# A change to a kernel

A Trainium2 kernel in Tile. Each change is traced through the code before it is run; then its result is given, and at the end why.

## The inputs

From the reference program:

~~~python
kernel_name = 'mk_gnn_resnorm_d1_gnn_128_55a191'
def setup_inputs(seed: int = 0):
    np.random.seed(seed)
    _w = jnp.asarray
    def _rec_inputs():
        import jax
        import jax.numpy as jnp
        _gk = jax.random.key(seed)
        x = -1.785e-05 + 0.08841 * jax.random.normal(jax.random.fold_in(_gk, 1), (50000, 128), jnp.float32)
        _s = jax.random.randint(jax.random.fold_in(_gk, 2), (400000,), 0, 50000, jnp.int32)
        _d = jax.random.randint(jax.random.fold_in(_gk, 3), (400000,), 0, 50000, jnp.int32)
        _loop = jnp.arange(50000, dtype=jnp.int32)
        src = jnp.concatenate([_s, _d, _loop])
        dst = jnp.concatenate([_d, _s, _loop])
        _o = jnp.argsort(dst, stable=True)
        src = src[_o]
        dst = dst[_o]
        edge_type_16 = jax.random.randint(jax.random.fold_in(_gk, 12), (850000,), 0, 16, jnp.int32)
        return x, src, dst, edge_type_16
    x, src, dst, edge_type_16 = _rec_inputs()
    def _L0_gnn_setup():
        import jax, jax.numpy as jnp
        import numpy as np
        N_ENT = 50000
        N_REL = 16
        N_BASES = 8
        H_DIM = 128
        N_EDGES = 800000
        def _rgcn_layer(h, src, dst, rel, basis, w_comp, loop_w, bias):
            W = jnp.einsum('rb,bio->rio', w_comp, basis)
            seg = dst.astype(jnp.int32) * N_REL + rel.astype(jnp.int32)
            agg = jax.ops.segment_sum(h[src], seg, num_segments=N_ENT * N_REL)
            agg = agg.reshape(N_ENT, N_REL, -1)
            msg = jnp.einsum('nri,rio->no', agg, W)
            out = msg + h @ loop_w + bias
            return jax.nn.relu(out)
        key = jax.random.key(seed)
        ks = jax.random.split(key, 12)
        s = 1.0 / np.sqrt(H_DIM)
        inp = {'entity_emb': jax.random.normal(ks[0], (N_ENT, H_DIM), jnp.float32) * s, 'basis1': jax.random.normal(ks[1], (N_BASES, H_DIM, H_DIM), jnp.float32) * s, 'w_comp1': jax.random.normal(ks[2], (N_REL, N_BASES), jnp.float32) * (1.0 / np.sqrt(N_BASES)), 'loop_w1': jax.random.normal(ks[3], (H_DIM, H_DIM), jnp.float32) * s, 'bias1': jnp.zeros((H_DIM,), jnp.float32), 'basis2': jax.random.normal(ks[4], (N_BASES, H_DIM, H_DIM), jnp.float32) * s, 'w_comp2': jax.random.normal(ks[5], (N_REL, N_BASES), jnp.float32) * (1.0 / np.sqrt(N_BASES)), 'loop_w2': jax.random.normal(ks[6], (H_DIM, H_DIM), jnp.float32) * s, 'bias2': jnp.zeros((H_DIM,), jnp.float32), 'src': jax.random.randint(ks[7], (N_EDGES,), 0, N_ENT, jnp.int32), 'dst': jax.random.randint(ks[8], (N_EDGES,), 0, N_ENT, jnp.int32), 'rel_type': jax.random.randint(ks[9], (N_EDGES,), 0, N_REL, jnp.int32)}
        return inp
    _L0_gnn_all = _L0_gnn_setup()
    _L0_gnn_in = {k: v for k, v in _L0_gnn_all.items() if k in ('basis1', 'w_comp1', 'loop_w1', 'bias1', 'basis2', 'w_comp2', 'loop_w2', 'bias2', )}
    del _L0_gnn_all
    return {
        "x": x,
        "src": src,
        "dst": dst,
        "edge_type_16": edge_type_16,
        "L0_gnn_basis1": _L0_gnn_in["basis1"],
        "L0_gnn_w_comp1": _L0_gnn_in["w_comp1"],
        "L0_gnn_loop_w1": _L0_gnn_in["loop_w1"],
        "L0_gnn_bias1": _L0_gnn_in["bias1"],
        "L0_gnn_basis2": _L0_gnn_in["basis2"],
        "L0_gnn_w_comp2": _L0_gnn_in["w_comp2"],
        "L0_gnn_loop_w2": _L0_gnn_in["loop_w2"],
        "L0_gnn_bias2": _L0_gnn_in["bias2"],
    }
~~~

## The kernel

This version passes the check below. Parts that the changes do not touch are left out, as marked.

~~~python
from contextlib import ExitStack
import concourse.bass as bass
import concourse.tile as tile
from concourse import mybir
from concourse._compat import with_exitstack
from concourse.bass import ds
F32 = mybir.dt.float32
I32 = mybir.dt.int32
BF16 = mybir.dt.bfloat16
U8 = mybir.dt.uint8
U16 = mybir.dt.uint16
AF = mybir.ActivationFunctionType
OP = mybir.AluOpType
AX = mybir.AxisListType
PSUM = bass.MemoryType.PSUM
DRAM = bass.MemoryType.DRAM
P = 128
EPR = 850000
ROW = 10
WN = 12
K = P // WN
S = K * WN
RUN = 672
HALF = K // 2
LIVE = HALF * P
BITS = 6
LK = 64
LBITS = 10
FETCH = 2
AT = 8
PER = 5
Q = AT // 2
# ... lines 33 to 39 stand in the diff
LAG = BATCH + 2
EPS = 1e-5
def divisor(n, most):
    return max(d for d in range(1, most + 1) if n % d == 0)
@with_exitstack
def tile_rgcn_resnorm(
    ctx: ExitStack,
    tc: tile.TileContext,
    x: bass.AP,
    edges: bass.AP,
    row_last: bass.AP,
    basis1: bass.AP,
    w_comp1: bass.AP,
    loop_w1: bass.AP,
    bias1: bass.AP,
    basis2: bass.AP,
    w_comp2: bass.AP,
    loop_w2: bass.AP,
    bias2: bass.AP,
    out: bass.AP,
):
    nc = tc.nc
    N, D = x.shape
    NR, NB = w_comp1.shape
    E = edges.shape[1] // 3
    R, M = -(-E // RUN), E - N
    C = -(-M // (K * P))
    NG = -(-R // P)
    GN, NGR = J * P, -(-N // (J * P))
    T = P // NR // 2
    ROWS = list(range(0, 2 * C, P)) if 2 * C <= P else [0, *range(P - 8, 2 * C, P)]
    NP = NG * P * LIVE
    def needed(j):
        end = min(2 * C, ROWS[j + 1] if j + 1 < len(ROWS) else 2 * C) * LIVE
        return min(NG - 1, -(-(end + LIVE) * E // (M * RUN * P)) - 1) if j else 0
    assert D == P and N >= P and edges.shape[0] == 1 and AT * NR == P and PER * NB * WN <= BANK and AT * PER * NB == WEIGHTS and PER == HALF and S <= P and C >= 4 and M > 0 and N % C == 0 and N % J == 0 and J * D == BANK and C % BATCH == 1 and C > 4 * BATCH and RUN - LK // 2 == LIVE and 2 * C <= NG * P and N <= 1 << 16 and E % ROW == 0
    full, rest = divmod(N, P)
    U = divisor(full, 15)
    assert E < 1 << 24 and 2 * N < 1 << 24
# ... lines 79 to 85 stand in the diff
    ps_c = ctx.enter_context(tc.tile_pool(name="ps_c", bufs=1, space=PSUM))
    col = consts.tile([P, P], F32, name="col")
    nc.gpsimd.iota(col, pattern=[[1, P]], base=0, channel_multiplier=0, allow_small_or_imprecise_dtypes=True)
    part = consts.tile([P, 1], F32, name="part")
    nc.gpsimd.iota(part, pattern=[[0, 1]], base=0, channel_multiplier=1, allow_small_or_imprecise_dtypes=True)
    ident = consts.tile([P, P], F32, name="ident")
    nc.vector.tensor_scalar(ident, col, part, None, op0=OP.is_equal)
# ... lines 93 to 116 stand in the diff
            bs = consts.tile([P, NB, D], F32, name=f"basis{n}")
            nc.scalar.dma_start(bs, basis.rearrange("b i o -> i b o"))
            BASIS.append(bs)
            wc = consts.tile([P, NR, NB], F32, name=f"comp{n}")
            nc.scalar.dma_start(
                wc, bass.AP(tensor=w_comp.tensor, offset=w_comp.offset, ap=[[0, P], [NB, NR], [1, NB]])
            )
            COMP.append(wc)
            lw = consts.tile([P, D], F32, name=f"loop{n}")
            nc.scalar.dma_start(lw, loop_w)
            LOOP.append(lw)
# ... lines 128 to 145 stand in the diff
    def gather(to, of, idx):
        return nc.gpsimd.indirect_dma_start(
            out=to, out_offset=None, in_=of, in_offset=bass.IndirectOffsetOnAxis(ap=idx, axis=0)
        )
    def turned(h, m, sb):
        tp = ps_o.tile([P, BANK], F32, name="po")
        nc.tensor.transpose(tp[:, :m], h, ident[:m, :m])
        hT = sb.tile([P, P], F32, name="hT")
        nc.scalar.copy(hT[:, :m], tp[:, :m])
        return hT[:, :m]
    def column(j, first, ap):
        return bass.AP(tensor=edges.tensor, offset=edges.offset + j * E + first, ap=ap)
# ... lines 158 to 163 stand in the diff
    nc.gpsimd.iota(col4, pattern=[[J, P]], base=0, channel_multiplier=0, allow_small_or_imprecise_dtypes=True)
    first_of = consts.tile([1, C], F32, name="first_of")
    apart_by = consts.tile([P, 1], F32, name="apart_by")
    bad = consts.tile([1, 1], I32, name="bad")
    squares = consts.tile([P, NG], F32, name="squares")
    odd = consts.tile([P, 1], F32, name="odd")
    picked = consts.tile([P, 5 * NG + len(ROWS) + 2], F32, name="picked")
    ones = consts.tile([P, P], F32, name="ones")
    place = consts.tile([P, RUN], F32, name="place")
    bit = fixed[:, WEIGHTS + WN :].bitcast(I32)
    spread = [consts.tile([HALF, S], F32, name=f"spread{h}") for h in range(2)]
    within = consts.tile([P, 1], F32, name="within")
    odd_i = consts.tile([P, 1], I32, name="odd_i")
    nc.gpsimd.iota(odd_i, pattern=[[0, 1]], base=0, channel_multiplier=1)
    nc.vector.tensor_scalar(odd_i, odd_i, 1, None, op0=OP.bitwise_and)
    nc.vector.tensor_copy(odd, odd_i)
    nc.vector.tensor_scalar(apart_by, odd, float(NP), None, op0=OP.mult)
    nc.vector.memset(ones, 1.0)
    nc.gpsimd.iota(place, pattern=[[1, RUN]], base=0, channel_multiplier=0, allow_small_or_imprecise_dtypes=True)
    nc.vector.memset(squares, 0.0)
    nc.vector.memset(picked, 0.0)
    def set_up(pool):
        for h in range(2):
            nc.gpsimd.iota(
                spread[h],
                pattern=[[1, S]],
                base=-h * HALF * WN,
                channel_multiplier=-WN,
                allow_small_or_imprecise_dtypes=True,
            )
            ahead = pool.tile([HALF, S], F32, name="ahead")
            nc.vector.tensor_scalar(ahead, spread[h], 0.0, None, op0=OP.is_ge)
            nc.vector.scalar_tensor_tensor(spread[h], spread[h], float(WN), ahead, op0=OP.is_lt, op1=OP.mult)
        later = pool.tile([HALF, 1], F32, name="later")
        nc.vector.tensor_scalar(later, part[:HALF], float(HALF), None, op0=OP.add)
        po = ps_o.tile([P, BANK], F32, name="po")
        nc.tensor.matmul(po[:S, :1], spread[0], part[:HALF], start=True, stop=False)
        nc.tensor.matmul(po[:S, :1], spread[1], later, start=False, stop=True)
        nc.vector.scalar_tensor_tensor(within[:S], po[:S, :1], float(-WN), part[:S], op0=OP.mult, op1=OP.add)
        yield
        none = pool.tile([P, NL // P], I32, name="none")
# ... lines 205 to 208 left out
    def read(j, to, first, step, length):
        whole = max(0, min(P, (E - length - first) // step + 1))
        at = j * E + first
        if whole:
            nc.sync.dma_start(
                to[:whole], bass.AP(tensor=edges.tensor, offset=edges.offset + at, ap=[[step, whole], [1, length]])
            )
        for row in range(whole, P):
            left = min(E - first - row * step, length)
            if left > 0:
                nc.sync.dma_start(
                    to[row : row + 1, :left],
                    bass.AP(tensor=edges.tensor, offset=edges.offset + at + row * step, ap=[[left, 1], [1, left]]),
                )
    def closed_up(word, low, last, bits, wanted=None):
        for b in range(bits):
            step = 1 << b
            end = last - step
            if wanted is not None:
# ... lines 228 to 235 left out
    def runs(g, pool, asked):
        r0 = g * P
        m = min(P, R - r0)
        word = pool.tile([P, RUN], I32, name="word")
        d_i = pool.tile([P, RUN + 1], I32, name="d_i")
        r_i = pool.tile([P, RUN], I32, name="r_i")
# ... lines 242 to 249 left out
        s_i = pool.tile([P, RUN], I32, name="s_i")
# ... lines 251 to 255 left out
        halves = word.bitcast(U16).rearrange("p (e h) -> p e h", h=2)
# ... lines 257 to 268 left out
        if ends:
            nc.vector.tensor_scalar(taken, part, float(m - 1), float(RUN), op0=OP.is_lt, op1=OP.mult)
            some = pool.tile([P, 1], F32, name="some")
# ... lines 272 to 279 left out
        nc.vector.scalar_tensor_tensor(to, part, float(RUN), first, op0=OP.mult, op1=OP.subtract)
# ... lines 281 to 294 left out
        both = pool.tile([P, LIVE], F32, name="both")
# ... lines 296 to 325 left out
        before = [ROWS[j + 1] for j in range(len(ROWS) - 1) if needed(j) < g]
# ... lines 327 to 334 left out
    def loops_of(g, pool, m, d_i, k_f, r_i, loop, loops, asked):
        word = pool.tile([P, RUN], I32, name="l_word")
        halves = word.bitcast(U16).rearrange("p (e h) -> p e h", h=2)
        nc.scalar.activation(halves[:, :, 0], r_i, AF.Identity, bias=1.0)
        nc.vector.tensor_tensor(k_f, place, k_f, op=OP.subtract)
        yield
        nc.vector.tensor_tensor(halves[:, :, 1], k_f, loop, op=OP.mult)
        yield
        yield from closed_up(word, 16, RUN, LBITS, LK)
        rel = pool.tile([P, LK], I32, name="l_rel")
        nc.vector.scalar_tensor_tensor(
            rel, col[:, :LK], loops, halves[:, :LK, 0], op0=OP.is_lt, op1=OP.mult
        )
        to = pool.tile([P, 1], I32, name="l_to")
        nc.vector.scalar_tensor_tensor(to, odd, float(NL), d_i[:, 0:1], op0=OP.mult, op1=OP.add)
        yield
        nc.vector.tensor_scalar(picked[0:1, 5 * g + 4 : 5 * g + 5], d_i[0:1, 0:1], float(asked()), None, op0=OP.is_ge)
        nc.gpsimd.indirect_dma_start(
            out=LREL,
            out_offset=bass.IndirectOffsetOnAxis(ap=to[:m], axis=0),
            in_=rel[:m],
# ... lines 356 to 358 left out
    def rows_of(j, pool):
        r0 = ROWS[j]
        m = (ROWS[j + 1] if j + 1 < len(ROWS) else 2 * C) - r0
        parts = [pool.tile([P, LIVE, 2], F32, name=name) for name in ("full", "parts")]
        for h in range(2):
            nc.sync.dma_start(
                parts[h][:m],
                FULL[h * NP + r0 * LIVE : h * NP + (r0 + m) * LIVE].rearrange("(p e) w -> p e w", e=LIVE),
# ... lines 367 to 369 left out
        srcf = pool.tile([P, LIVE], F32, name="both")
        nc.vector.tensor_tensor(srcf[:m], parts[0][:m, :, 0], parts[1][:m, :, 0], op=OP.add)
        node = pool.tile([P, RUN], I32, name="word")[:, :LIVE]
        nc.vector.tensor_tensor(node[:m], parts[0][:m, :, 1], parts[1][:m, :, 1], op=OP.add)
        halves = node.bitcast(U16).rearrange("p (e h) -> p e h", h=2)
        yield
        def put(of, to):
            at = to[:, r0 * HALF : (r0 + m) * HALF].rearrange("e (r k) -> e k r", k=HALF)
            for k0 in range(0, HALF, BANK // P):
                n = min(BANK // P, HALF - k0)
                tp = ps_a.tile([P, BANK], F32, name="pa")
                for k in range(n):
                    nc.tensor.transpose(
                        tp[:, k * P : k * P + m], of[:m, (k0 + k) * P : (k0 + k + 1) * P], ident[:m, :m]
                    )
                t = tp[:, : n * P].rearrange("e (k r) -> e k r", r=P)[:, :, :m]
                if to is src:
                    placed = nc.vector.tensor_scalar(at[:, k0 : k0 + n, :], t, float(N - 1), None, op0=OP.min)
                else:
                    placed = nc.scalar.copy(at[:, k0 : k0 + n, :], t)
            return placed
        placed = put(srcf, src)
        begin = pool.tile([P, HALF], F32, name="begin")
        tiles = halves[:m, :, 0].rearrange("p (k e) -> p k e", e=P)
        nc.vector.tensor_copy(begin[:m], tiles[:, :, 0])
        keyf = pool.tile([P, RUN], I32, name="l_word").bitcast(F32)[:, :LIVE]
        nc.vector.tensor_tensor(
            keyf[:m].rearrange("p (k e) -> p k e", e=P),
            tiles,
            begin[:m, :, None].to_broadcast([m, HALF, P]),
            op=OP.subtract,
        )
        if (r0 + m) * LIVE > M:
            last = pool.tile([P, 1], F32, name="last")
            nc.vector.tensor_scalar(
                last, part, -float(LIVE), float(M - 1 - r0 * LIVE), op0=OP.mult, op1=OP.add
            )
            beyond = pool.tile([P, LIVE], F32, name="real")
            nc.vector.tensor_scalar(
# ... lines 409 to 419 stand in the diff
        offs = pool.tile([HALF, P], F32, name="offs")
        nc.scalar.copy(offs[:, :m], po[:HALF, :m])
        c0, cs = r0 // 2, m // 2
        half = offs[:, :m].rearrange("k (c h) -> k c h", h=2)
        nc.vector.tensor_copy(first_of[:, c0 : c0 + cs], half[0:1, :, 0])
        yield
        po = ps_o.tile([P, BANK], F32, name="po")
        for h in range(2):
            nc.tensor.matmul(po[:S, :cs], spread[h], half[:, :, h], start=h == 0, stop=h == 1)
        at_i = pool.tile([P, P // 2], I32, name="at_i")
        nc.vector.tensor_scalar(at_i[:S, :cs], po[:S, :cs], within[:S], None, op0=OP.add)
        j_i = pool.tile([P, P // 2], I32, name="j_i")
        nc.vector.tensor_scalar(j_i[:S, :cs], at_i[:S, :cs], J - 1, None, op0=OP.bitwise_and)
        yield
        nc.vector.tensor_tensor(node4[:S, c0 : c0 + cs], at_i[:S, :cs], j_i[:S, :cs], op=OP.subtract)
        nc.vector.tensor_tensor(
            which[:S, c0 : c0 + cs, :],
            j_i[:S, :cs, None].to_broadcast([S, cs, J]),
            col[:S, None, :J].to_broadcast([S, cs, J]),
            op=OP.is_equal,
        )
        yield
        nc.vector.scalar_tensor_tensor(
            srcf[:m],
            keyf[:m],
            float(WN - 1),
            ones[:m, 0:1].to_broadcast([m, LIVE]),
            op0=OP.is_le,
            op1=OP.mult,
# ... lines 449 to 451 left out
    def count_up(pool):
        last = 5 * NG + len(ROWS)
        off = pool.tile([1, C], F32, name="off_all")
        even = pool.tile([1, C], F32, name="even")
        nc.gpsimd.iota(
            even,
            pattern=[[N // C, C]],
            base=0,
            channel_multiplier=0,
            allow_small_or_imprecise_dtypes=True,
        )
        nc.vector.tensor_tensor(off, first_of, even, op=OP.subtract)
        for i, (most, op) in enumerate(((-NEAR, OP.is_ge), (NEAR, OP.is_le))):
            nc.vector.scalar_tensor_tensor(
                even,
                off,
                float(most),
                ones[0:1, 0:1].to_broadcast([1, C]),
                op0=op,
                op1=OP.mult,
# ... lines 472 to 474 left out
        nc.vector.tensor_reduce(pick[:, 0:1], squares, AX.X, OP.add)
        nc.vector.tensor_reduce(pick[:, 1:2], picked, AX.X, OP.add)
        total = ps_o.tile([P, BANK], F32, name="po")
        nc.tensor.matmul(total[:1, :2], ones[:, 0:1], pick, start=True, stop=True)
        off = pool.tile([1, 2], F32, name="off2")
        nc.vector.tensor_scalar(off[:, 0:1], total[:1, 0:1], float(N), None, op0=OP.not_equal)
        nc.vector.tensor_scalar(
            off[:, 1:2], total[:1, 1:2], float(E + 2 * NG * (P + 1) + 2 * C), None, op0=OP.not_equal
        )
        nc.vector.tensor_tensor(bad, off[:, 0:1], off[:, 1:2], op=OP.max)
    def normed(t, k, m, to, sb):
# ... lines 486 to 496 left out
        nc.vector.scalar_tensor_tensor(nm[:m], mv[:m, :, 0], -1.0, rs[:m], op0=OP.mult, op1=OP.mult)
        yield
        for j in range(k):
            nc.scalar.activation(to[:, j, :], t[:, j, :], AF.Identity, bias=nm[:m, j : j + 1], scale=rs[:m, j : j + 1])
    def chunked():
        with (
            tc.tile_pool(name="pr", bufs=1) as pr,
            tc.tile_pool(name="hp", bufs=2) as hp,
            tc.tile_pool(name="sb", bufs=3) as sb,
        ):
            def ks(c):
                return min(K, -(-M // P) - c * K)
            ALONE = C - BATCH - 1
            def nodes(g):
                return min(GN, N - g * GN) // J
            def first(g):
                return max(0, -(-(g * GN - NEAR) // (N // C)) - 1)
            def final(g):
# ... lines 515 to 583 stand in the diff
                lw = lws[0]
                po = ps_o.tile([P, BANK], F32, name="po")
                for j in range(J):
                    nc.tensor.transpose(po[:, j * P : j * P + m], h[:m, j, :], ident[:m, :m])
                    if j % 2:
                        yield
                hT = sb.tile([P, J, P], F32, name="hT", bufs=2)
                nc.scalar.copy(hT[:, :, :m], po.rearrange("p (j e) -> p j e", j=J)[:, :, :m])
                hTs[g] = hT
                yield
                ls = sb.tile([P, J, D], F32, name="ls")
                lss[g] = ls
                few = BANK // D
                if g == 0:
                    nc.vector.tensor_copy(by[:, NB, :], BIAS[n])
                for j in range(J):
                    for b in range(0, NB, few):
                        hb = ps_o.tile([P, BANK], F32, name="po")
                        nc.tensor.matmul(
                            hb[:m],
                            hT[:, j, :m],
                            BASIS[n][:, b : b + few, :].rearrange("p b d -> p (b d)"),
# ... lines 606 to 608 left out
                        nc.vector.tensor_tensor(
                            by[:m, b : b + few, :],
                            hb[:m].rearrange("p (b d) -> p b d", d=D),
                            lw[:m, j, g % T, b : b + few, None].to_broadcast([m, few, D]),
                            op=OP.mult,
                        )
                        if b + few < NB:
                            yield
                    nc.vector.tensor_reduce(ls[:m, j, :], by[:m].rearrange("p b d -> p d b"), AX.X, OP.add)
                    yield
            def slots(c, k, aT, n):
                for _ in range(NB):
                    yield
                ps = ps_o.tile([P, BANK], F32, name="po")
                for b in range(NB):
                    nc.tensor.matmul(
                        ps[: k * WN, :D], aT[:, b, : k * WN], BASIS[n][:, b, :], start=b == 0, stop=b == NB - 1
                    )
                yield spread_out(c, ps[:, :D])
            def spread_out(c, of):
                k = ks(c) * WN
                st = sb.tile([P, J, D], F32, name="slots", bufs=BATCH)
                nc.vector.tensor_tensor(
                    st[:k],
                    of[:k, None, :].to_broadcast([k, J, D]),
                    which[:k, c, :, None].to_broadcast([k, J, D]),
                    op=OP.mult,
                )
                return st
            def slots_of_batch(c, aT, st, n):
                for _ in range(2):
                    yield
                ps = ps_o.tile([P, BANK], F32, name="po")
                for b in range(NB):
                    nc.tensor.matmul(
                        ps[:, : BATCH * S], BASIS[n][:, b, :], aT[:, b, :], start=b == 0, stop=b == NB - 1
                    )
                by_slot = sb.tile([P, BATCH * S], F32, name="by_slot", bufs=1)
                nc.scalar.copy(by_slot, ps[:, : BATCH * S])
                for _ in range(NB - 2):
                    yield
                po = ps_o.tile([P, BANK], F32, name="po")
                for q in range(BATCH):
                    nc.tensor.transpose(po[:S, q * P : (q + 1) * P], by_slot[:, q * S : (q + 1) * S], ident)
                    if q == 1:
                        yield
                for q in range(BATCH):
                    st[c + q] = spread_out(c + q, po[:, q * P : (q + 1) * P])
# ... lines 657 to 659 left out
            def masks_of(c):
                k, masks = ks(c) * WN, []
                for g in range(NGR):
                    if first(g) <= c <= final(g):
# ... lines 664 to 667 left out
                        masks.append((g, own[:k]))
                return masks
            def to_nodes(c, n):
                k, ended = ks(c) * WN, []
                of = st.pop(c)
                for g, own in masks.pop(c):
                    m = nodes(g)
                    if c == first(g):
                        sums[g] = ps_n.tile([P, BANK], F32, name="pn")
                        if n:
                            xw = xws[g] = sb.tile([P, J, D], F32, name="xw", bufs=2)
                            nc.sync.dma_start(xw[:m], of_group(x, g))
                    nc.tensor.matmul(
                        sums[g],
                        own,
                        of[:k].rearrange("s j d -> s (j d)"),
# ... lines 684 to 686 left out
                    if c == first(g):
                        hT = hTs.pop(g)
                        for j in range(J):
                            nc.tensor.matmul(
                                sums[g][:m, j * D : (j + 1) * D], hT[:, j, :m], LOOP[n], start=False, stop=False
                            )
                    if c == final(g):
                        ended.append(g)
                return ended
            def finish(g, n):
                m = nodes(g)
                ls = lss.pop(g)[:m]
                nc.vector.tensor_tensor(ls, sums.pop(g)[:m].rearrange("p (j d) -> p j d", j=J), ls, op=OP.add)
# ... lines 700 to 703 left out
                else:
                    nc.vector.scalar_tensor_tensor(ls, ls, 0.0, xws.pop(g)[:m], op0=OP.max, op1=OP.add)
                    yield
                    yield from normed(ls, J, m, ls, sb)
                    nc.sync.dma_start(of_group(out, g), ls)
                yield
            def done(steps):
                for _ in steps:
                    pass
            loaded, stored = [0], [1]
            rest_of_set_up = set_up(pr)
            next(rest_of_set_up)
            first_runs = runs(0, pr, lambda: 0)
            filled = next(first_runs)
            for _ in range(BITS + 2):
                next(first_runs)
            first_rows = rows_of(0, pr)
            next(first_rows)
            placed = next(first_rows)
# ... lines 723 to 726 left out
            done(rest_of_set_up)
            done(first_rows)
            ready = [0]
            def later_rows():
                g = 0
                for j in range(1, len(ROWS)):
                    while g < needed(j):
                        g += 1
                        yield from runs(g, pr, lambda: loaded[0])
                        stored[0] = g + 1
                    yield from rows_of(j, pr)
                    ready[0] = j
                while g < NG - 1:
                    g += 1
                    yield from runs(g, pr, lambda: loaded[0])
                    stored[0] = g + 1
            coming = later_rows()
# ... lines 744 to 752 stand in the diff
                        grid[:, None, :].to_broadcast([P, ks(c), WN]),
                        key[:, c * K : c * K + ks(c), None].to_broadcast([P, ks(c), WN]),
                        op=OP.is_equal,
                    )
# ... lines 757 to 763 stand in the diff
                    return hot
                def sum_up(c):
                    at = c % BATCH * S
                    for st[c] in slots(c, ks(c), aTs[c // BATCH][:, :, at : at + S], n):
                        yield
                def added_in(c):
                    if c < ALONE + 2:
                        return [c - LAG] if c >= LAG else []
                    at = ALONE - BATCH + 2 * (c - ALONE - 2)
                    return [at, at + 1] if c < C else list(range(at, C))
                def own_of_all():
                    for g in range(NGR):
                        while now[0] < min(first(g) + LAG - 5, C - LAG - 2):
                            yield
                        if n == 0 and g % T == 0:
                            end = min(N, (g + T) * GN)
                            while stored[0] < min(NG, -(-(end + NEAR) * E // (N * RUN * P))):
                                next(coming)
                            loaded[0] = end
                        yield from from_itself(g, of, n)
                        made[0] = g + 1
                def add(c):
# ... lines 786 to 792 stand in the diff
                        if t in (1, 3, 6, 9):
                            next(summing, None)
                    elif 1 <= t <= 4:
                        for _ in range(NB // 4):
                            next(summing, None)
                        if t == 4:
                            done(summing)
                            if c == C - 1:
                                done(sum_up(c - 1))
                    if t in (2, 6, 9) and ending:
                        if next(ending[0], 0) == 0:
                            ending.pop(0)
                    if t == 8:
                        for one in added_in(c):
                            add(one)
                tiles = -(-M // P)
                def row_of(t):
                    turn, k = divmod(n * tiles + t, RING * PER)
                    return rows[k if turn % 2 == 0 else k // PER * PER + PER - 1 - k % PER]
                def fetch(some):
# ... lines 813 to 820 stand in the diff
                    now[0] = c
                    if n == 0 and c:
                        next(coming, None)
                        while ready[0] + 1 < len(ROWS) and 2 * min(C, c + FETCH + 5) > ROWS[ready[0] + 1]:
# ... lines 825 to 835 stand in the diff
                    aT, place_of = aTs[c // BATCH], c % BATCH * S
                    if c >= ALONE + 2:
                        if c == ALONE + 2:
                            done(summing)
                        summing = sum_up(c - 2)
                    elif c % BATCH == 0:
                        summing = slots_of_batch(c - BATCH, aTs[c // BATCH - 1], st, n) if c else iter(())
                    for k in range(0, K, PER):
                        m = min(PER, ks(c) - k)
                        if m > 0:
                            pa = ps_a.tile([P, BANK], F32, name="pa")
                        for i in range(PER):
                            if i < m:
                                nc.tensor.matmul(
                                    pa[:, i * NB * WN : (i + 1) * NB * WN],
                                    row_of(c * K + k + i),
                                    hot[:, k + i].rearrange("e b w -> e (b w)"),
                                    start=True,
                                    stop=True,
                                )
                            if i == m - 1:
                                at = c * K + k + RING * PER
                                fetch(range(at, at + PER))
                                nc.scalar.copy(
                                    aT[:, :, place_of + k * WN : place_of + (k + m) * WN].rearrange(
                                        "d b (i w) -> d i b w", w=WN
# ... lines 862 to 875 stand in the diff
                        beginning.close()
                    if n == 0 and c == C - 1:
                        done(coming)
                        count_up(pr)
                done(owning)
                for one in added_in(C):
                    masks[one] = masks_of(one)
                    if one == C - 1:
                        done(sum_up(one))
                    add(one)
                for each in ending:
                    done(each)
            ordered.close()
    def summed():
        L1 = dram.tile([N, D], F32, name="L1")
        L2 = dram.tile([N, D], F32, name="L2")
        with tc.tile_pool(name="io", bufs=2) as io, tc.tile_pool(name="sbf", bufs=2) as sb:
            before = io.tile([P, P], F32, name="before", bufs=1)
            nc.vector.tensor_scalar(before, col, part, None, op0=OP.is_lt)
            def components(rl, p, n):
                hot = sb.tile([P, ROW, NR], F32, name="hot")
                nc.vector.tensor_tensor(
                    hot[:p],
                    col[:p, None, :NR].to_broadcast([p, ROW, NR]),
                    rl[:, :, None].to_broadcast([p, ROW, NR]),
                    op=OP.is_equal,
                )
                each = sb.tile([P, ROW, NB, NR], F32, name="each", bufs=1)
                nc.vector.tensor_tensor(
                    each[:p],
                    hot[:p, :, None, :].to_broadcast([p, ROW, NB, NR]),
                    COMP[n].rearrange("p r b -> p b r")[:p, None, :, :].to_broadcast([p, ROW, NB, NR]),
                    op=OP.mult,
                )
                comp = sb.tile([P, ROW, NB], F32, name="comp")
                nc.vector.tensor_reduce(comp[:p], each[:p], AX.X, OP.add)
                return comp[:p]
            def load(of, n0, k, m, name):
                t = io.tile([P, U, D], F32, name=name)
                nc.sync.dma_start(t[:m, :k, :], of[ds(n0, k * m), :].rearrange("(j p) d -> p j d", p=m))
                return t
            def looped(h, n, L, m, n0):
                op = ps_n.tile([P, BANK], F32, name="pn")[:, :D]
                nc.tensor.matmul(op[:m], turned(h, m, sb), LOOP[n], start=True, stop=True)
                s = sb.tile([P, D], F32, name="sl")
                nc.vector.tensor_add(s[:m], op[:m], BIAS[n][:m])
# ... lines 922 to 927 left out
            def norm(s, xt, m, n0):
                t = sb.tile([P, D], F32, name="tf")
                nc.vector.scalar_tensor_tensor(t[:m], s, 0.0, xt, op0=OP.max, op1=OP.add)
# ... lines 931 to 933 left out
            def nodes(of, then, also=None):
                def body(n0, k, m):
                    ht = load(of, n0, k, m, "ht")
                    xt = load(also, n0, k, m, "xf") if also is not None else None
                    for j in range(k):
                        then(ht[:m, j, :], xt[:m, j, :] if xt is not None else None, m, n0 + j * m)
# ... lines 940 to 943 left out
            def added(h, n, L):
                def block(r0, p):
                    raw = io.tile([P, 3, ROW], I32, name="raw_f")
                    for j in range(3):
                        nc.sync.dma_start(
                            raw[:p, j, :],
                            edges[:, ds(r0 * ROW + j * E, p * ROW)].rearrange("o (p e) -> (o p) e", e=ROW),
# ... lines 951 to 958 left out
                    for e in range(ROW):
# ... lines 960 to 963 left out
                        for b in range(NB):
# ... lines 965 to 973 left out
                            of = mb[:p, b % (BANK // D) * D : (b % (BANK // D) + 1) * D]
# ... lines 975 to 980 left out
                        tp = ps_o.tile([P, BANK], F32, name="po")
                        nc.tensor.transpose(tp[:p, :p], at.to_broadcast([p, p]), ident[:p, :p])
                        same = sb.tile([P, P], F32, name="same")
# ... lines 984 to 1021 left out
def build(arrays):
    import concourse.bacc as _bacc
    nc = _bacc.Bacc("TRN2", target_bir_lowering=False, num_devices=1)
    args = [
        nc.dram_tensor(name, a.shape, mybir.dt.from_np(a.dtype), kind="ExternalInput").ap()
        for name, a in arrays.items()
    ]
    args.append(nc.dram_tensor("out_0_dram", arrays["in_x_dram"].shape, F32, kind="ExternalOutput").ap())
# ... lines 1030 to 1032 left out
def laid_out(inputs):
    import numpy as np
    src, dst, rel = (np.asarray(inputs[k]).reshape(-1, EPR) for k in ("src", "dst", "edge_type_16"))
# ... lines 1036 to 1047 left out
~~~

## The check

Each version is built for the chip and then run in the instruction-level simulator with its race detector on. The run must end, and the outputs must be finite and agree with the reference within bounds. A version can fail by a data race, a semaphore race, a deadlock, NaN or inf, wrong values, a read of memory that it has not written, or a refusal by the build. The simulator fills memory that was never written with NaN and refuses most reads of bytes that still belong to an earlier tile. Tile gives a tile its slot at its first write; tiles of one tag take their slots in the order in which the code first writes them, while other ready work may be reordered; a deadlock over slots is found when the kernel is built.

## Change 1, to the kernel above

~~~diff
--- before.py
+++ after.py
@@ -33,7 +33,7 @@
 BANK = 512
 WEIGHTS = AT * PER * 8
 BITS_AT_ONCE = BANK - WEIGHTS - WN
-RING = 6
+RING = 5
 J = 4
 NEAR = 128
 BATCH = 4
@@ -79,7 +79,6 @@
     dram = ctx.enter_context(tc.tile_pool(name="dram", bufs=1, space=DRAM))
     H1 = dram.tile([N, D], F32, name="H1")
     FULL = dram.tile([2 * NP, 2], F32, name="FULL")
-    REL = dram.tile([2 * C, LIVE], U8, name="REL")
     NL = -(-(N + LK) // GN) * GN
     LREL = dram.tile([2 * NL, 1], I32, name="LREL")
     consts = ctx.enter_context(tc.tile_pool(name="consts", bufs=1))
@@ -93,24 +92,11 @@
     fixed = ps_c.tile([P, BANK], F32, name="fixed")
     grid = fixed[:, WEIGHTS : WEIGHTS + WN]
     nc.vector.tensor_copy(grid, col[:, :WN])
+    of_rel = col[:, : NR + 1]
     eps = consts.tile([P, 1], F32, name="eps")
     nc.vector.memset(eps, EPS)
-    COMP, BASIS, LOOP, BIAS, EACH = [], [], [], [], []
-    its_rel = consts.tile([P, 1], F32, name="its_rel")
-    its_rel1 = consts.tile([P, 1], F32, name="its_rel1")
+    COMP, BASIS, LOOP, BIAS = [], [], [], []
     def weighed():
-        steps = consts.tile([P, AT - 1], F32, name="steps")
-        nc.gpsimd.iota(
-            steps, pattern=[[NR, AT - 1]], base=NR, channel_multiplier=0, allow_small_or_imprecise_dtypes=True
-        )
-        passed = consts.tile([P, AT - 1], F32, name="passed")
-        nc.vector.tensor_scalar(passed, steps, part, None, op0=OP.is_le)
-        its_tile = consts.tile([P, 1], F32, name="its_tile")
-        nc.vector.tensor_reduce(its_tile, passed, AX.X, OP.add)
-        nc.vector.scalar_tensor_tensor(its_rel, its_tile, float(-NR), part, op0=OP.mult, op1=OP.add)
-        nc.vector.tensor_scalar(its_rel1, its_rel, 1.0, None, op0=OP.add)
-        one_tile = consts.tile([P, AT], F32, name="one_tile")
-        nc.vector.tensor_scalar(one_tile, col[:, :AT], its_tile, None, op0=OP.is_equal)
         for n, (basis, w_comp, loop_w, bias) in enumerate(
             ((basis1, w_comp1, loop_w1, bias1), (basis2, w_comp2, loop_w2, bias2))
         ):
@@ -128,18 +114,6 @@
             b = consts.tile([P, D], F32, name=f"bias{n}")
             nc.scalar.dma_start(b, bass.AP(tensor=bias.tensor, offset=bias.offset, ap=[[0, P], [1, D]]))
             BIAS.append(b)
-            ec = consts.tile([P, NB], F32, name=f"ec{n}")
-            nc.scalar.dma_start(
-                ec, bass.AP(tensor=w_comp.tensor, offset=w_comp.offset, ap=[[0, AT], [NB, NR], [1, NB]])
-            )
-            each = consts.tile([P, AT, NB], F32, name=f"each{n}")
-            nc.vector.tensor_tensor(
-                each,
-                ec[:, None, :].to_broadcast([P, AT, NB]),
-                one_tile[:, :, None].to_broadcast([P, AT, NB]),
-                op=OP.mult,
-            )
-            EACH.append(each)
     ps_a = ctx.enter_context(tc.tile_pool(name="ps_a", bufs=2, space=PSUM))
     ps_o = ctx.enter_context(tc.tile_pool(name="ps_o", bufs=3, space=PSUM))
     ps_n = ctx.enter_context(tc.tile_pool(name="ps_n", bufs=2, space=PSUM))
@@ -158,6 +132,7 @@
     rows = [consts.tile([P, D], F32, name=f"g{i}") for i in range(RING * PER)]
     src = consts.tile([P, 2 * C * HALF], I32, name="src")
     key = consts.tile([P, 2 * C * HALF], U8, name="key")
+    rel = consts.tile([P, 2 * C * HALF], U8, name="rel")
     node4 = consts.tile([P, C], F32, name="node4")
     which = consts.tile([P, C, J], U8, name="which")
     col4 = consts.tile([P, P], F32, name="col4")
@@ -409,11 +384,11 @@
                 beyond[:m], place[:m, :LIVE], last[:m], 64.0, op0=OP.is_gt, op1=OP.mult
             )
             nc.vector.tensor_tensor(keyf[:m], beyond[:m], keyf[:m], op=OP.max)
-        rel8 = pool.tile([P, LIVE], U8, name="rel8")
-        nc.scalar.copy(rel8[:m], halves[:m, :, 1])
-        nc.sync.dma_start(REL[r0 : r0 + m], rel8[:m])
+        relf = pool.tile([P, LIVE], F32, name="relf")
+        nc.scalar.copy(relf[:m], halves[:m, :, 1])
         yield placed
         put(keyf, key)
+        put(relf, rel)
         yield
         po = ps_o.tile([P, BANK], F32, name="po")
         nc.tensor.transpose(po[:HALF, :m], begin[:m], ident[:m, :m])
@@ -515,69 +490,69 @@
                 return min(C - 1, ((g + 1) * GN - 1 + NEAR) // (N // C))
             def of_group(of, g):
                 return of[g * GN : g * GN + nodes(g) * J, :].rearrange("(p j) d -> p j d", j=J)
+            def summed_over(kinds, k, n):
+                terms = hp.tile([P, 2 * K, NB, NR], F32, name="terms", bufs=1)[:, :k]
+                nc.vector.tensor_tensor(
+                    terms,
+                    kinds[:, :, None, :].to_broadcast([P, k, NB, NR]),
+                    COMP[n].rearrange("p r b -> p b r")[:, None, :, :].to_broadcast([P, k, NB, NR]),
+                    op=OP.mult,
+                )
+                return terms
             def weights(c, n):
-                m = min(AT, 2 * (C - c)) * NR
-                rel = hp.tile([P, LIVE], U8, name="rel")
-                nc.sync.dma_start(
-                    rel[:m],
-                    bass.AP(
-                        tensor=REL.tensor, offset=REL.offset + 2 * c * LIVE, ap=[[LIVE, m // NR], [0, NR], [1, LIVE]]
-                    ),
+                k = ks(c) + (ks(c + 1) if c + 1 < C else 0)
+                kinds = hp.tile([P, 2 * K, NR], BF16, name="kinds", bufs=1)[:, :k]
+                nc.vector.tensor_tensor(
+                    kinds,
+                    of_rel[:, None, :NR].to_broadcast([P, k, NR]),
+                    rel[:, c * K : c * K + k, None].to_broadcast([P, k, NR]),
+                    op=OP.is_equal,
                 )
-                is_rel = hp.tile([P, LIVE], F32, name="is_rel", bufs=1)
-                nc.vector.tensor_scalar(is_rel[:m], rel[:m], its_rel[:m], None, op0=OP.is_equal)
+                terms = summed_over(kinds, k, n)
                 yield
-                pm = fixed[:, :WEIGHTS]
-                of = pm.rearrange("e (t j) -> e t j", t=AT)
-                for j in range(PER):
-                    nc.tensor.matmul(
-                        of[:, :, j * NB : (j + 1) * NB],
-                        is_rel[:m, j * P : (j + 1) * P],
-                        EACH[n][:m],
-                        start=True,
-                        stop=True,
-                    )
-                yield pm.rearrange("e (t b) -> e t b", b=NB)
+                pm = hp.tile([P, 2 * K, NB], F32, name="pm")
+                nc.vector.tensor_reduce(pm[:, :k], terms, AX.X, OP.add)
+                weighed_for[c] = pm[:, :K]
+                weighed_for[c + 1] = pm[:, K:]
+                yield
             def loop_weights(g, n):
                 few = min(T, NGR - g)
-                m = few * NR
-                rel = hp.tile([P // 2, 2, GN], I32, name="lrel", bufs=1)
+                which_rel = hp.tile([P, 2, T, J], I32, name="lrel", bufs=1)
                 for h in range(2):
                     nc.sync.dma_start(
-                        rel[:m, h, :],
+                        which_rel[:, h, :few, :],
                         bass.AP(
                             tensor=LREL.tensor,
                             offset=LREL.offset + h * NL + g * GN,
-                            ap=[[GN, few], [0, NR], [1, GN]],
+                            ap=[[J, P], [GN, few], [1, J]],
                         ),
                     )
                 yield
-                is_rel = rel.bitcast(F32)
+                both = hp.tile([P, 2, T * J, NR], BF16, name="both_kinds", bufs=1)
                 for h in range(2):
-                    nc.vector.tensor_scalar(is_rel[:m, h, :], rel[:m, h, :], its_rel1[:m], None, op0=OP.is_equal)
-                    if h == 0:
-                        yield
-                po = ps_o.tile([P, BANK], F32, name="po")
-                of = po[:, : J * T * NB].rearrange("p (j t) -> p j t", j=J)
-                for j in range(J):
-                    for h in range(2):
-                        nc.tensor.matmul(
-                            of[:, j, :],
-                            is_rel[:m, h, :].rearrange("k (p j) -> k p j", j=J)[:, :, j],
-                            EACH[n][:m, :T, :].rearrange("k t b -> k (t b)"),
-                            start=h == 0,
-                            stop=h == 1,
-                        )
-                lw = hp.tile([P, J, T, NB], F32, name="lw")
-                nc.scalar.copy(lw, of.rearrange("p j (t b) -> p j t b", b=NB))
-                yield lw
+                    nc.vector.tensor_tensor(
+                        both[:, h, : few * J],
+                        of_rel[:, None, 1 : NR + 1].to_broadcast([P, few * J, NR]),
+                        which_rel[:, h].rearrange("p t j -> p (t j)")[:, : few * J, None].to_broadcast([P, few * J, NR]),
+                        op=OP.is_equal,
+                    )
+                nc.vector.tensor_tensor(
+                    both[:, 0, : few * J], both[:, 0, : few * J], both[:, 1, : few * J], op=OP.add
+                )
+                yield
+                terms = summed_over(both[:, 0, : few * J], few * J, n)
+                yield
+                lw = hp.tile([P, T * J, NB], F32, name="lw")
+                nc.vector.tensor_reduce(lw[:, : few * J], terms, AX.X, OP.add)
+                yield lw.rearrange("p (t j) b -> p j t b", t=T)
             def from_itself(g, of, n):
                 m = nodes(g)
                 h = sb.tile([P, J, D], F32, name="h_own", bufs=1)
                 nc.sync.dma_start(h[:m], of_group(of, g))
                 if g % T == 0:
                     for some in loop_weights(g, n):
-                        lws[:] = [some]
+                        if some is not None:
+                            lws[:] = [some]
                         yield
                 else:
                     yield
@@ -744,9 +719,11 @@
             ordered = ExitStack()
             ordered.enter_context(tc.manual_schedule(engines={mybir.EngineType.PE, mybir.EngineType.Pool, mybir.EngineType.DVE, mybir.EngineType.Activation}))
             for n, of in enumerate((x, H1)):
+                weighed_for = {}
                 aTs, st, hots, masks, sums, lss, xws, hTs, lws, ending = {}, {}, {}, {}, {}, {}, {}, {}, [], []
                 by = hp.tile([P, NB + 1, D], F32, name="by", bufs=1)
-                def hot_of(c, pm):
+                def hot_of(c):
+                    pm = weighed_for.pop(c)
                     own = hp.tile([P, K, WN], BF16, name="own")
                     nc.vector.tensor_tensor(
                         own[:, : ks(c)],
@@ -757,7 +734,7 @@
                     hot = hp.tile([P, K, NB, WN], F32, name="hot", bufs=3)
                     nc.vector.tensor_tensor(
                         hot[:, : ks(c)],
-                        pm[:, c % Q * K : c % Q * K + ks(c), :, None].to_broadcast([P, ks(c), NB, WN]),
+                        pm[:, : ks(c), :, None].to_broadcast([P, ks(c), NB, WN]),
                         own[:, : ks(c), None, :].to_broadcast([P, ks(c), NB, WN]),
                         op=OP.mult,
                     )
@@ -786,7 +763,9 @@
                     for g in to_nodes(c, n):
                         assert made[0] > g
                         ending.append(finish(g, n))
-                def beside(t, c, owning, summing):
+                def beside(t, c, owning, summing, weighing):
+                    if t in (2, 8):
+                        next(weighing, None)
                     if t in (0, 5, 7):
                         next(owning, None)
                     if c < ALONE + 2:
@@ -813,8 +792,6 @@
                     for t in some:
                         if t < tiles:
                             gather(row_of(t), of, src[:, t : t + 1])
-                weigh = weights(0, n)
-                next(weigh)
                 now, made = [0], [0]
                 owning = own_of_all()
                 for c in range(C):
@@ -825,11 +802,12 @@
                             next(coming)
                     if c == 0:
                         fetch(range(RING * PER))
-                        pm = next(weigh)
-                        hots[0] = hot_of(0, pm)
-                        hots[1] = hot_of(1, pm)
+                        done(weights(0, n))
+                        hots[0] = hot_of(0)
+                        hots[1] = hot_of(1)
                         if n == 0:
                             done(first_runs)
+                    weighing = weights(c + 2, n) if c % 2 == 0 and c + 2 < C else iter(())
                     hot = hots.pop(c)
                     if c % BATCH == 0:
                         aTs[c // BATCH] = hp.tile([P, NB, BATCH * S], F32, name="aT")
@@ -862,14 +840,9 @@
                                     ),
                                     pa[:, : m * NB * WN].rearrange("d (i b w) -> d i b w", i=m, w=WN),
                                 )
-                            beside(k + i, c, owning, summing)
+                            beside(k + i, c, owning, summing, weighing)
                     if c + 2 < C:
-                        if (c + 2) % Q == 0:
-                            pm = next(weigh)
-                        hots[c + 2] = hot_of(c + 2, pm)
-                        if c + 3 < C and (c + 3) % Q == 0:
-                            weigh = weights(c + 3, n)
-                            next(weigh)
+                        hots[c + 2] = hot_of(c + 2)
                     for one in added_in(c + 1) if c + 1 < C else ():
                         masks[one] = masks_of(one)
                     if n == 0 and c == 3:
~~~

### Trace

1. The diff, hunk by hunk.
 - `RING = 5`: `rows` shrinks from 30 to 25 tiles of 512 bytes.
 - DRAM `REL` is removed.
 - `of_rel = col[:, : NR + 1]` is added. `its_rel`, `its_rel1`, `steps`, `passed`, `one_tile`, `ec*` and `each*` are removed.
 - `rel` is a new consts tile, [P, 6250] U8.
 - `rows_of`: `rel8` and its DMA become `relf` (F32) and `put(relf, rel)`, which adds two `pa` banks per call.
 - `summed_over`: new `terms`, tag in `hp`, `bufs=1`, called by `weights` and `loop_weights`.
 - `weights`: `kinds`, `terms` and `pm` on the Vector engine. The matmuls into `fixed[:, :WEIGHTS]` are gone.
 - `loop_weights`: `lrel`, `both_kinds`, `terms` and `lw`. Its matmuls and its `po` are gone.
 - `hot_of` takes `weighed_for.pop(c)`. `beside` takes `weighing`, stepped at t 2 and 8. The `weigh` generator is gone from the c loop.

2. Constants. K = 10, S = 120, C = ceil(800000/1280) = 625, so `ks(c)` = 10 for every c. N//C = 80, GN = 512, NGR = 98, T = 4, LAG = 6. NL = 50176. `ROWS` is 0, 120, 248, ..., 1144, and the last block has 106 rows.

3. Ring. Does a fetch overwrite a row tile still in use? `at = c * K + k + RING * PER` runs at `i == m - 1`, after the five matmuls of its group. Tile t+25 lies in the next turn, in the same group of five, with the order inside the group reversed, so it lands on tiles whose matmuls are already traced. In pass 1 the base is 6250 = 250*25, a group boundary. At c the fetch reaches (10c+5+25+4)/10, below c+4, and `c + FETCH + 5` covers that. Closed.

4. `rel`. `put` writes `at = to[:, r0 * HALF : (r0 + m) * HALF]`, the layout that `key` has, so column t holds edge tile t. The copy is ScalarE reading PSUM and writing U8 to SBUF, a legal direction. `weights(c)` reads columns 10c to 10c+19. With c+2 that is up to tile row 2(c+4), and the loop waits for rows up to 2(c+7). `done(first_rows)` precedes `weights(0)`. The last block ends at 1250*640 = 800000 = M, so no column lies beyond the edges. `loops_of` has its own local `rel`, which does not touch this one. Closed by `put(relf, rel)`.

5. The four `pa` tiles of one step. `put` can be traced from `own_of_all` inside an open `pa` group, which leaves one free slot. Each transpose group is followed by its own copy, so that slot is freed and taken again in order. No held tile waits on a later one.

6. `pm` timing. Is `weighed_for[c + 2]` set before `hot_of(c + 2)`? For even c, t=2 traces `kinds` and `terms`, and t=8 traces the reduce and both assignments. `hot_of(c + 2)` follows t=9. For odd c, for instance 1, `hot_of(3)` uses what `weights(2)` left at c=0. At c=622 `weights(624)` has k = 10, and the extra entry 625 is never popped. Two `pm` slots suffice, as the older one is last read at c-1. Closed.

7. Operands. `kinds` is BF16 holding 0 or 1, exact. `terms` and `pm` are F32, and the reduce accumulates in F32. `terms` has three free dims, like `hot`. `which_rel` reads LREL at h*NL + g*GN + t*512 + 4p + j, so element (p, t, j) is the node that `of_group` gives to partition p, slot j. `of_rel[:, None, 1 : NR + 1]` matches the stored rel+1, and a zero entry matches nothing. The `both[:, 0]` add writes in place over the same elements. The values agree with what `lw` held before.

8. Space. Added: 6250 (`rel`), 1920 (`relf` over `rel8`), 10240 (`terms`), 640, 1280 (`pm`), 128, 1024: about 21.5 KB. Removed: 2560 (rows), 1280, 2560, 4096, and about 0.8 KB of small constants. Net growth is about 10 KB per partition. Several tiles of `pr` and `sb` stand in left-out lines, so the total cannot be formed.

9. `terms` has one slot and two users, each of which yields between writing and reducing it. Can the two interleave? In `weights`, `terms = summed_over(kinds, k, n)`, then `yield`, then `nc.vector.tensor_reduce(pm[:, :k], terms, AX.X, OP.add)`. These fall at t=2 and t=8 of even c. In `loop_weights` the steps are: first DMAs, second `both`, third `terms = summed_over(both[:, 0, : few * J], few * J, n)`, fourth the `lw` reduce. Owning steps are at t = 0, 5, 7.

10. First trip, g=0. The wait is `now[0] < min(first(g) + LAG - 5, ...)` with first(0) = 0, so it ends at c=1. Steps: c=1 t=0 DMAs, t=5 `both`, t=7 `terms`, c=2 t=0 reduce. `weights(2)` was reduced at c=0 t=8, and `weights(4)` writes at c=2 t=2. No overlap here.

11. Next trip, g=4. first(4) = ceil((2048-128)/80) - 1 = 23, so the wait ends at now = 24. Is the generator still busy with g=3? first(3) = ceil(1408/80) - 1 = 17, so g=3 starts at c=18 t=0. It makes 1 + 2 + 1 + 8 = 12 yields, three per c, and so ends before c=23. Group 4 therefore starts at c=24 t=0: DMAs at t=0, `both` at t=5, `terms` at t=7. c=24 is even, so `weighing = weights(26, n)` wrote its `terms` at t=2 and reduces it at t=8.

12. Vector order at c=24 is then: write terms(weights 26) at t=2, write terms(loop 4) at t=7, reduce terms(weights 26) at t=8. With `bufs=1` the t=7 write needs the slot, and the slot is released only after the t=8 reduce. Could the reduce move ahead? `tc.manual_schedule(engines={... DVE ...})` is open around the loop until `ordered.close()`, so the Vector engine keeps the order of the code. The write stands ahead of the reduce that it waits for. Different tags would avoid this, but both tiles come from the same line with name `terms`. The cycle stands on every schedule in that order.

13. Remaining places. At an even c, a `loop_weights` pair at t=0 and 5 would trap the t=2 write in the same way. The removed use of `fixed[:, :WEIGHTS]` leaves no reader, as `hot_of` now reads `weighed_for`.

14. Weighing. Indices, layouts and values hold. Space is open but unproved. The single `terms` slot, held across a yield by one generator and written by the other at n=0, c=24, t=7, gives a certain wait cycle on the Vector engine. Slot cycles are found at build, so the forecast is a deadlock reported by the build.

Verdict before the run: it deadlocks (chance of passing: 5 in 100).

### Result

The version deadlocked.

~~~text
DeadlockException: Deadlock detected!
Tile xw_47509 (needed by I-47510, InstDMACopy from kernel.py::654) is waiting for a slot of tag 'xw' (without tag= or offset=, a tile's tag is its name) of pool 'sb' (bufs=2); all of that tag's slots are held by xw_46735, xw_47017.
Tile d_i_3284 (needed by I-3286, InstDMACopy from kernel.py::188) is waiting for a slot of tag 'd_i' (without tag= or offset=, a tile's tag is its name) of pool 'pr' (bufs=1); all of that tag's slots are held by d_i_560.
Tile s_i_3289 (needed by I-3290, InstDMACopy from kernel.py::188) is waiting for a slot of tag 's_i' (without tag= or offset=, a tile's tag is its name) of pool 'pr' (bufs=1); all of that tag's slots are held by s_i_565.
Tile r_i_6038 (needed by I-6041, InstDMACopy from kernel.py::188) is waiting for a slot of tag 'r_i' (without tag= or offset=, a tile's tag is its name) of pool 'pr' (bufs=1); all of that tag's slots are held by r_i_3285.
Tile terms_2350 (needed by I-2351, InstTensorTensor from kernel.py::495) is waiting for a slot of tag 'terms' (without tag= or offset=, a tile's tag is its name) of pool 'hp' (bufs=1); all of that tag's slots are held by terms_2311.
Tile h_own_3293 (needed by I-3294, InstDMACopy from kernel.py::551) is waiting for a slot of tag 'h_own' (without tag= or offset=, a tile's tag is its name) of pool 'sb' (bufs=1); all of that tag's slots are held by h_own_2833.
If the tiles on a line above must be live at the same time, raise bufs= for their tag or give some of them another tag.
  line 1018, in kernel: nc = build(arrays)
  line 1003, in build: with tile.TileContext(nc) as tc:
~~~

## Trying a fix

Steps 11 and 12 hold. The message's terms_2311 is the tile of weights(26), written at c=24, t=2; terms_2350 is that of loop_weights(4), at t=7, ahead of the reduce at t=8 that frees the one slot. Both generators must write and reduce terms in one step.

~~~diff
--- before.py
+++ after.py
@@ -510,5 +510,4 @@
                 )
                 terms = summed_over(kinds, k, n)
-                yield
                 pm = hp.tile([P, 2 * K, NB], F32, name="pm")
                 nc.vector.tensor_reduce(pm[:, :k], terms, AX.X, OP.add)
@@ -542,5 +541,4 @@
                 yield
                 terms = summed_over(both[:, 0, : few * J], few * J, n)
-                yield
                 lw = hp.tile([P, T * J, NB], F32, name="lw")
                 nc.vector.tensor_reduce(lw[:, : few * J], terms, AX.X, OP.add)
~~~

Each terms tile is now read before either generator yields, so no later write stands ahead of its reduce, and no space is added. loop_weights returns to the three steps it had before the change, which keeps the order around the po tiles. weighed_for is filled at t=2, before hot_of. Any fault hidden behind this one remains open; the first deadlock may have masked it. Chance of passing: 77 in 100.

The patched version passed the check.

The pass confirms that `terms` no longer deadlocks and that the space suffices; the patched version was not run on a chip. It cures the fault. Other Vector work can no longer stand between write and reduce. No run tested either hunk alone, so "must write and reduce terms in one step" is too strong: a tag per caller would also part this pair. That the ids are c=24's tiles is likely, not printed.

## Why change 1 failed

The rule comes from the code, with one slot and a fixed order, and from the message: on an engine under `manual_schedule`, a write that needs a one-slot tag must not stand ahead of the last read that frees the slot. Before the change, `weights` and `loop_weights` shared no one-slot tag. `is_rel` of `weights` was a tile of its own, and the loop's was a view of its `lrel` tile.

On a chip. The build stops while the instructions are being ordered, so no program exists and nothing reaches a chip.

The trace in hindsight. The verdict before the run was right. Steps 9, 11 and 12 decided it and hold: one slot, two users that yield while holding it, and the order at c=24. Step 13's pair at t=0 and 5 is conditional, and the patched version closes it too, as neither generator yields while it holds `terms`.

The pass of the patched version settles the space left open in step 8, since it keeps the same tiles. It also supports steps 3, 4 and 7 on ring, layout and values, in the simulator. With `weights` alone changed, the t=7 write would follow a finished reduce; with `loop_weights` alone changed, it would still stand between t=2 and t=8. Neither was run. In `weights`, the step at t=8 now has no work left.

To carry over. When a helper with a `bufs=1` tile is called from two generators interleaved on a manually ordered engine, lay out the steps of both and check that no `yield` separates a tile's write from its last read while the other generator can write the same tag.
